# A change to a kernel

A Trainium2 kernel in Tile. Each change is traced through the code before it is run; then its result is given, and at the end why.

## The inputs

The reference program's inputs, by name, type and shape:

~~~text
L0_attn_x: float32 [4, 1024, 128]
L0_attn_W_in: float32 [128, 512]
L0_attn_conv_w: float32 [256, 4]
L0_attn_conv_b: float32 [256]
L0_attn_W_xproj: float32 [256, 40]
L0_attn_W_dt: float32 [8, 256]
L0_attn_b_dt: float32 [256]
L0_attn_A_log: float32 [256, 16]
L0_attn_D: float32 [256]
L0_attn_W_out: float32 [256, 128]
L0_ffn_wg: float32 [128, 8]
L0_ffn_w1: float32 [8, 128, 512]
L0_ffn_b1: float32 [8, 512]
L0_ffn_w2: float32 [8, 512, 128]
L0_ffn_b2: float32 [8, 128]
L1_attn_Wq: float32 [128, 128]
L1_attn_Wk: float32 [128, 128]
L1_attn_Wv: float32 [128, 128]
L1_attn_Wo: float32 [128, 128]
L1_attn_Wf1: float32 [128, 8]
L1_attn_Wf2: float32 [8, 128]
L1_attn_Wg1: float32 [128, 8]
L1_attn_Wg2: float32 [8, 128]
L1_attn_norm_weight: float32 [128]
L1_ffn_phi_w: float32 [2048, 128]
L1_ffn_phi_b: float32 [2048]
L1_ffn_expert_w: float32 [64, 128, 128]
L1_ffn_expert_b: float32 [64, 128]
~~~

## The kernel

This version passes the check below. Parts that the changes do not touch are left out, as marked.

~~~python
from contextlib import ExitStack
import concourse.bass as bass
import concourse.tile as tile
from concourse import mybir
from concourse._compat import with_exitstack
from concourse.masks import make_identity, make_upper_triangular
F32 = mybir.dt.float32
I32 = mybir.dt.int32
AF = mybir.ActivationFunctionType
ALU = mybir.AluOpType
AX = mybir.AxisListType
PSUM = bass.MemoryType.PSUM
DRAM = bass.MemoryType.DRAM
P = 128
B, S, D = 4, 1024, 128
T = B * S
NT = T // P
EPS = 1e-5
E, K, H, CAP = 8, 2, 512, 1024
NHC = H // P
NSLOT = E * CAP
NSB = NSLOT // P
DI, DS, DC, DR = 256, 16, 4, 8
NC = DI // P
NE, PS = 64, 32
NS = NE * PS
NSC = NS // P
NH, HD = 16, 8
COLS = {}
# ... lines 30 to 42 left out
NCOLS = _n
@with_exitstack
def macaron_kernel(ctx: ExitStack, tc: tile.TileContext, a: dict, out: bass.AP):
    nc = tc.nc
    const = ctx.enter_context(tc.tile_pool(name="const", bufs=1))
    small = ctx.enter_context(tc.tile_pool(name="small", bufs=2))
    dram = ctx.enter_context(tc.tile_pool(name="dram", bufs=1, space=DRAM))
    x = const.tile([P, NT, D], F32, name="x")
# ... lines 51 to 53 left out
    def load(name, shape, pool=const):
        t = pool.tile(shape, F32, name=name, tag=name)
        nc.scalar.dma_start(out=t, in_=a[name])
        return t
    cols = load("cols", [P, NCOLS])
    wg = load("wg", [D, E])
    ident = const.tile([P, P], F32, name="ident")
    make_identity(nc, ident)
    eps_t = const.tile([P, 1], F32, name="eps_t")
    nc.gpsimd.memset(eps_t, EPS)
    def ln_stats():
        mv = small.tile([P, NT, 2], F32, name="mv")
        for j in range(NT):
            st = small.tile([P, 6], F32, name="st", bufs=4)
            nc.vector.bn_stats(st, x[:, j, :])
            nc.vector.bn_aggr(mv[:, j, :], st)
        rstd = small.tile([P, NT], F32, name="rstd")
        nc.scalar.activation(rstd, mv[:, :, 1], AF.Sqrt, bias=eps_t)
        nc.vector.reciprocal(rstd, rstd)
        return mv, rstd
    def ln_apply(dst, j, mv, rstd):
        nc.vector.tensor_scalar(
            dst, x[:, j, :], mv[:, j, 0:1], rstd[:, j : j + 1], ALU.subtract, ALU.mult
        )
    def moe_layer(w1, w2, b2, tag):
        xn_d = dram.tile([T, D], F32, name=f"xn_d{tag}")
        eo_d = dram.tile([NSLOT, D], F32, name=f"eo_d{tag}")
        mv, rstd = ln_stats()
        with ExitStack() as s:
            rp = s.enter_context(tc.tile_pool(name=f"route{tag}", bufs=1))
            idx = rp.tile([P, NSB], I32, name="idx")
            slot_i = rp.tile([P, K, NT], I32, name="slot_i")
            gate = rp.tile([P, K, NT], F32, name="gate")
            with ExitStack() as s1:
                tp = s1.enter_context(tc.tile_pool(name=f"rtmp{tag}", bufs=1))
                wk = s1.enter_context(tc.tile_pool(name=f"rwork{tag}", bufs=3))
                ps = s1.enter_context(tc.tile_pool(name=f"rps{tag}", bufs=2, space=PSUM))
                ps1 = s1.enter_context(tc.tile_pool(name=f"rps1{tag}", bufs=1, space=PSUM))
                tri = tp.tile([P, P], F32, name="tri")
                make_upper_triangular(nc, tri, val=1.0, diag=False)
                ones = tp.tile([P, P], F32, name="ones")
                nc.gpsimd.memset(ones, 1.0)
                iota = tp.tile([P, P], F32, name="iota")
# ... lines 97 to 100 left out
                tok = tp.tile([P, NT], F32, name="tok")
# ... lines 102 to 105 left out
                rev = tp.tile([P, E], F32, name="rev")
# ... lines 107 to 110 left out
                keep = tp.tile([P, E, K * NT], F32, name="keep")
                nc.gpsimd.memset(keep, 1.0)
                nc.gpsimd.memset(keep[:, :, 0:1], 0.0)
                lg = ps1.tile([P, NT, E], F32, name="lg")
                xn_v = xn_d.rearrange("(j p) d -> p j d", p=P)
                for j in range(0, NT, 4):
                    xn = wk.tile([P, 4, D], F32, name="xn")
                    pt = ps.tile([P, 4, P], F32, name="pt")
# ... lines 119 to 122 left out
                    xT = wk.tile([P, 4, P], F32, name="xT")
# ... lines 124 to 128 left out
                sc = tp.tile([P, NT, E], F32, name="sc")
                m = tp.tile([P, K, NT], F32, name="m")
                t1 = tp.tile([P, NT], F32, name="t1")
# ... lines 132 to 142 left out
                mask = tp.tile([P, E, K, NT], F32, name="mask")
                ei = tp.tile([P, K, NT], F32, name="ei")
                eq = tp.tile([P, NT, E], F32, name="eq")
# ... lines 146 to 165 left out
                pre = ps1.tile([P, E * K * NT], F32, name="pre")
                nc.tensor.matmul(pre, tri, mask_f, start=True, stop=True)
                tot_p = ps1.tile([P, E * K * NT], F32, name="tot_p")
                nc.tensor.matmul(tot_p, ones, mask_f, start=True, stop=True)
                tot = tp.tile([P, E * K * NT], F32, name="tot")
                nc.scalar.copy(tot, tot_p)
                pos = tp.tile([P, E * K * NT], F32, name="pos")
# ... lines 173 to 178 left out
                loc = tp.tile([P, K * NT], F32, name="loc")
# ... lines 180 to 182 left out
                valid = tp.tile([P, K * NT], F32, name="valid")
                nc.vector.tensor_scalar(valid, loc, float(CAP), None, ALU.is_lt)
                nc.vector.tensor_scalar(loc, loc, float(CAP - 1), None, ALU.min)
                slot = tp.tile([P, K * NT], F32, name="slot")
# ... lines 187 to 191 left out
                t2 = tp.tile([P, NT], F32, name="t2")
# ... lines 193 to 200 left out
                sd = tp.tile([P, K * NT], F32, name="sd")
# ... lines 202 to 205 left out
                sd_i = tp.tile([P, K * NT], I32, name="sd_i")
                nc.vector.tensor_copy(sd_i, sd)
                hl_i = tp.tile([P, 2, K * NT], I32, name="hl_i")
# ... lines 209 to 214 left out
                hl = tp.tile([P, 2, K * NT], F32, name="hl")
                nc.vector.tensor_copy(hl, hl_i)
                inv = ps1.tile([P, NSB], F32, name="inv")
                for c in range(K * NT):
                    lo = wk.tile([P, P], F32, name="lo")
# ... lines 220 to 222 left out
                    hi = wk.tile([P, NSB], F32, name="hi")
# ... lines 224 to 231 left out
            with ExitStack() as s1:
                gp = s1.enter_context(tc.tile_pool(name=f"gath{tag}", bufs=8))
                wk = s1.enter_context(tc.tile_pool(name=f"ework{tag}", bufs=2))
                ps = s1.enter_context(tc.tile_pool(name=f"eps{tag}", bufs=2, space=PSUM))
                psh = s1.enter_context(tc.tile_pool(name=f"epsh{tag}", bufs=3, space=PSUM))
                eo_v = eo_d.rearrange("(c p) d -> p c d", p=P)
                for blk in range(NSB // 4):
                    e = blk * 4 * P // CAP
                    pt = ps.tile([P, 4, P], F32, name="pt")
                    for i in range(4):
                        c = blk * 4 + i
                        g = gp.tile([P, D], F32, name="g")
# ... lines 244 to 252 left out
                    dT = wk.tile([P, 4 * P], F32, name="dT")
                    nc.vector.tensor_copy(dT, pt.rearrange("p i q -> p (i q)"))
                    hT = wk.tile([P, NHC, 4 * P], F32, name="hT")
                    for hc in range(NHC):
                        ph = psh.tile([P, 4 * P], F32, name="ph")
# ... lines 258 to 264 left out
                    po = ps.tile([P, 4, D], F32, name="po")
# ... lines 266 to 274 left out
                    eo = wk.tile([P, 4, D], F32, name="eo", bufs=3)
# ... lines 276 to 279 left out
                for j in range(NT):
                    for k in range(K):
                        g = gp.tile([P, D], F32, name="r")
# ... lines 283 to 294 left out
    def mamba_layer():
        mv, rstd = ln_stats()
        with ExitStack() as s:
            wp = s.enter_context(tc.tile_pool(name="mw", bufs=1))
            bp = s.enter_context(tc.tile_pool(name="mb", bufs=1))
            wk = s.enter_context(tc.tile_pool(name="mwork", bufs=2))
            ps = s.enter_context(tc.tile_pool(name="mps", bufs=2, space=PSUM))
            psb = s.enter_context(tc.tile_pool(name="mpsb", bufs=2, space=PSUM))
            psy = s.enter_context(tc.tile_pool(name="mpsy", bufs=1, space=PSUM))
# ... lines 304 to 306 left out
            w_out = load("w_out", [P, NC, D], wp)
            def col(name, c):
                i = COLS[name].start + c
                return cols[:, i : i + 1]
            A = wp.tile([P, NC * DS], F32, name="A")
            nc.scalar.activation(A, cols[:, COLS["A_log"]], AF.Exp)
            nc.vector.tensor_scalar(A, A, -1.0, None, ALU.mult)
            for b in range(B):
                xT = bp.tile([P, S], F32, name="xT")
                for j in range(0, S // P, 4):
                    pt = ps.tile([P, 4, P], F32, name="pt", tag="mm")
                    for i in range(4):
                        xn = wk.tile([P, D], F32, name="xn", bufs=4)
# ... lines 320 to 324 left out
                up = bp.tile([P, NC, DC - 1 + S], F32, name="up")
                nc.gpsimd.memset(up[:, :, 0 : DC - 1], 0.0)
                zs = bp.tile([P, NC, S], F32, name="zs")
                uc = bp.tile([P, NC, S], F32, name="uc")
                for q in range(2 * NC):
                    c = q % NC
                    for h in range(2):
                        pu = ps.tile([P, 512], F32, name="pu", tag="mm")
# ... lines 333 to 354 left out
                dt = bp.tile([DR, S], F32, name="dt")
                Bm = bp.tile([DS, S], F32, name="Bm")
                Cm = bp.tile([DS, S], F32, name="Cm")
                for h in range(2):
                    hs = slice(h * 512, (h + 1) * 512)
                    for dst, o, n in ((dt, 0, DR), (Bm, DR, DS), (Cm, DR + DS, DS)):
                        pp = ps.tile([P, 512], F32, name="pp", tag="mm")
                        for c in range(NC):
                            nc.tensor.matmul(
                                pp[:n, :], w_x[:, c, o : o + n], uc[:, c, hs],
                                start=(c == 0), stop=(c == NC - 1),
                            )
                        nc.scalar.copy(dst[:, hs], pp[:n, :])
                delta = bp.tile([P, NC, S], F32, name="delta")
                du = bp.tile([P, NC, S], F32, name="du")
                vs, es, ws, ls = [], [], [], []
                for c in range(NC):
                    v = wk.tile([P, S], F32, name="v", tag="dA", bufs=3)
                    e = wk.tile([P, S], F32, name="e", tag="dBu")
                    for h in range(2):
                        hs = slice(h * 512, (h + 1) * 512)
                        pd = ps.tile([P, 512], F32, name="pd", tag="mm")
                        nc.tensor.matmul(
                            pd, w_dt[:, c * P : (c + 1) * P], dt[:, hs],
                            start=True, stop=True,
                        )
                        nc.scalar.activation(
                            v[:, hs], pd, AF.Identity, bias=col("b_dt", c)
                        )
                        nc.scalar.activation(e[:, hs], pd, AF.Abs, bias=col("b_dt", c))
                    vs.append(v)
                    es.append(e)
                for c in range(NC):
                    nc.scalar.activation(es[c], es[c], AF.Exp, scale=-1.0)
                for c in range(NC):
                    w = wk.tile([P, S], F32, name="w", tag="h", bufs=3)
                    nc.vector.tensor_scalar(w, es[c], 1.0, None, ALU.add)
                    l = wk.tile([P, S], F32, name="l", tag="hc")
                    nc.scalar.activation(l, w, AF.Ln)
                    nc.vector.scalar_tensor_tensor(
                        w, w, -1.0, es[c], ALU.add, ALU.subtract
                    )
                    ws.append(w)
                    ls.append(l)
                for c in range(NC):
                    nc.scalar.activation(es[c], ls[c], AF.Exp, scale=-1.0)
                    nc.vector.tensor_tensor(ws[c], ws[c], es[c], ALU.mult)
                    nc.vector.tensor_tensor(ls[c], ls[c], ws[c], ALU.subtract)
                    nc.vector.scalar_tensor_tensor(
                        delta[:, c, :], vs[c], 0.0, ls[c], ALU.max, ALU.add
                    )
                    nc.vector.tensor_tensor(
                        du[:, c, :], delta[:, c, :], uc[:, c, :], ALU.mult
                    )
                py = psy.tile([P, NC, S], F32, name="py")
                for n in range(DS):
                    bcs = []
                    for src, nm in ((Bm, "Bs"), (Cm, "Cs")):
                        t = wk.tile([P, S], F32, name=nm)
                        for h in range(2):
                            hs = slice(h * 512, (h + 1) * 512)
                            pb = psb.tile([P, 512], F32, name="pb")
                            nc.tensor.matmul(
                                pb, ident[:DS, n : n + 1].to_broadcast([DS, P]),
                                src[:, hs], start=True, stop=True,
                            )
                            nc.scalar.copy(t[:, hs], pb)
                        bcs.append(t)
                    Bs, Cs = bcs
                    for c in range(NC):
                        dA = wk.tile([P, S], F32, name="dA", tag="dA", bufs=3)
                        nc.scalar.activation(
                            dA, delta[:, c, :], AF.Exp,
                            scale=A[:, c * DS + n : c * DS + n + 1],
                        )
                        dBu = wk.tile([P, S], F32, name="dBu", tag="dBu")
                        nc.vector.tensor_tensor(dBu, du[:, c, :], Bs, ALU.mult)
                        hst = wk.tile([P, S], F32, name="hst", tag="h", bufs=3)
                        nc.vector.tensor_tensor_scan(
                            hst, dA, dBu, 0.0, ALU.mult, ALU.add
                        )
                        hc = wk.tile([P, S], F32, name="hc", tag="hc")
                        nc.gpsimd.tensor_tensor(hc, hst, Cs, ALU.mult)
                        for h in range(2):
                            hs = slice(h * 512, (h + 1) * 512)
                            nc.tensor.matmul(
                                py[:, c, hs], ident, hc[:, hs],
                                start=(n == 0), stop=(n == DS - 1),
                            )
                for c in range(NC):
                    nc.vector.scalar_tensor_tensor(
                        uc[:, c, :], uc[:, c, :], col("D", c), py[:, c, :],
                        ALU.mult, ALU.add,
                    )
                    nc.vector.tensor_tensor(
                        zs[:, c, :], zs[:, c, :], uc[:, c, :], ALU.mult
                    )
                for j in range(0, S // P, 4):
                    po = ps.tile([P, 4, D], F32, name="po", tag="mm")
                    for i in range(4):
                        ts = slice((j + i) * P, (j + i + 1) * P)
                        for c in range(NC):
                            nc.tensor.matmul(
                                po[:, i, :], zs[:, c, ts], w_out[:, c, :],
                                start=(c == 0), stop=(c == NC - 1),
                            )
                    jj = b * (S // P) + j
                    nc.vector.tensor_tensor(
                        x[:, jj : jj + 4, :], x[:, jj : jj + 4, :], po, ALU.add
                    )
    def soft_layer(phiT, phib, ew, eb, tag, last=False):
        mv, rstd = ln_stats()
        with ExitStack() as s:
            sp = s.enter_context(tc.tile_pool(name=f"soft{tag}", bufs=1))
            xT = sp.tile([P, T], F32, name="xT")
            yt = sp.tile([P, NSC, D], F32, name="yt")
            smod = sp.tile([P, 4, PS], F32, name="smod")
            sm0 = sp.tile([P, PS], F32, name="sm0")
            nc.vector.tensor_reduce(
                sm0, ident.rearrange("p (g s) -> p s g", s=PS), AX.X, ALU.add
            )
            nc.vector.tensor_copy(smod, sm0.unsqueeze(1).to_broadcast([P, 4, PS]))
            with ExitStack() as s1:
                mp = s1.enter_context(tc.tile_pool(name=f"smid{tag}", bufs=1))
                xs = mp.tile([P, NS], F32, name="xs")
                with ExitStack() as s2:
                    d1 = s2.enter_context(tc.tile_pool(name=f"sd{tag}", bufs=2))
                    xnp = s2.enter_context(tc.tile_pool(name=f"sxn{tag}", bufs=3))
                    psx = s2.enter_context(
                        tc.tile_pool(name=f"spsx{tag}", bufs=1, space=PSUM)
                    )
                    ps = s2.enter_context(
                        tc.tile_pool(name=f"sps{tag}", bufs=2, space=PSUM)
                    )
                    px = psx.tile([P, NS], F32, name="px")
                    HS = NS // 2
                    NG = HS // PS
                    for j0 in range(0, NT, 4):
                        xn = xnp.tile([P, 4, D], F32, name="xn")
                        pt = ps.tile([P, HS], F32, name="pt", tag="l")
                        for i in range(4):
                            ln_apply(xn[:, i, :], j0 + i, mv, rstd)
                            nc.tensor.transpose(
                                pt[:, i * P : (i + 1) * P], xn[:, i, :], ident
                            )
                        nc.scalar.copy(xT[:, j0 * P : (j0 + 4) * P], pt[:, : 4 * P])
                        for i in range(4):
                            j = j0 + i
                            for hf in range(2):
                                l = ps.tile([P, HS], F32, name="l", tag="l")
                                for q in range(2):
                                    o = hf * HS + q * 512
                                    lq = l[:, q * 512 : (q + 1) * 512]
                                    nc.tensor.matmul(
                                        lq, xT[:, j * P : (j + 1) * P],
                                        phiT[:, o : o + 512], start=True, stop=False,
                                    )
                                    nc.tensor.matmul(
                                        lq, ident[:, 0:1].to_broadcast([P, P]),
                                        phib[:, o : o + 512], start=False, stop=True,
                                    )
                                l3 = l.rearrange("p (n s) -> p n s", s=PS)
                                mx = d1.tile([P, NG], F32, name="mx")
                                nc.vector.tensor_reduce(mx, l3, AX.X, ALU.max)
                                ex = d1.tile([P, NG, PS], F32, name="ex")
                                bc = [P, NG, PS]
                                nc.vector.tensor_tensor(
                                    ex, l3, mx.unsqueeze(2).to_broadcast(bc), ALU.subtract
                                )
                                nc.scalar.activation(ex, ex, AF.Exp)
                                sm = d1.tile([P, NG], F32, name="sm")
                                nc.vector.tensor_reduce(sm, ex, AX.X, ALU.add)
                                nc.vector.reciprocal(sm, sm)
                                dm = d1.tile([P, NG, PS], F32, name="dm")
                                nc.gpsimd.tensor_tensor(
                                    dm, ex, sm.unsqueeze(2).to_broadcast(bc), ALU.mult
                                )
                                dmf = dm.rearrange("p n s -> p (n s)")
                                for q in range(2):
                                    o = hf * HS + q * 512
                                    nc.tensor.matmul(
                                        px[:, o : o + 512], xn[:, i, :],
                                        dmf[:, q * 512 : (q + 1) * 512],
                                        start=(j == 0), stop=(j == NT - 1),
                                    )
                    for q in range(4):
                        qs = slice(q * 512, (q + 1) * 512)
                        nc.vector.tensor_scalar(
                            xs[:, qs], px[:, qs], -33000.0, 65000.0, ALU.max, ALU.min
                        )
                ps = s1.enter_context(tc.tile_pool(name=f"smps{tag}", bufs=2, space=PSUM))
                xt = mp.tile([P, NSC, D], F32, name="xt")
                smv = mp.tile([P, NSC, 2], F32, name="smv")
                for c in range(0, NSC, 4):
                    pt = ps.tile([P, 4, P], F32, name="pt")
                    for i in range(4):
                        nc.tensor.transpose(
                            pt[:, i, :], xs[:, (c + i) * P : (c + i + 1) * P], ident
                        )
                    nc.scalar.copy(xt[:, c : c + 4, :], pt)
                    for i in range(4):
                        st = small.tile([P, 6], F32, name="st", bufs=4)
                        nc.vector.bn_stats(st, xt[:, c + i, :])
                        nc.vector.bn_aggr(smv[:, c + i, :], st)
                srs = mp.tile([P, NSC], F32, name="srs")
                nc.scalar.activation(srs, smv[:, :, 1], AF.Sqrt, bias=eps_t)
                nc.vector.reciprocal(srs, srs)
                for c in range(0, NSC, 4):
                    pt = ps.tile([P, 4, P], F32, name="pt")
# ... lines 564 to 570 left out
                    for i in range(4):
                        nc.tensor.transpose(pt[:, i, :], xt[:, c + i, :], ident)
                    xq = mp.tile([P, 4 * P], F32, name="xq", bufs=2)
                    nc.vector.tensor_copy(xq, pt.rearrange("p i q -> p (i q)"))
                    pe = ps.tile([P, 4, D], F32, name="pe")
                    for i in range(4):
                        for g in range(4):
                            o = i * P + g * PS
                            nc.tensor.matmul(
                                pe[g * PS : (g + 1) * PS, i, :], xq[:, o : o + PS],
                                ew[:, (c + i) * 4 + g, :], start=True, stop=True,
                            )
                    nc.vector.tensor_tensor(
                        yt[:, c : c + 4, :], pe, eb[:, c : c + 4, :], ALU.add
                    )
            with ExitStack() as s1:
                lp = s1.enter_context(tc.tile_pool(name=f"sl{tag}", bufs=2))
                wk = s1.enter_context(tc.tile_pool(name=f"swk{tag}", bufs=2))
                psl = s1.enter_context(tc.tile_pool(name=f"spl{tag}", bufs=3, space=PSUM))
                psm = s1.enter_context(tc.tile_pool(name=f"spm{tag}", bufs=3, space=PSUM))
                psy = s1.enter_context(tc.tile_pool(name=f"spy{tag}", bufs=2, space=PSUM))
                TB = 512
                out_v = out.rearrange("b (j p) d -> p (b j) d", p=P)
                for t in range(T // TB):
                    L = lp.tile([P, NSC, TB], F32, name="L")
                    for c in range(NSC):
                        pl = psl.tile([P, TB], F32, name="pl")
                        nc.tensor.matmul(
                            pl, phiT[:, c * P : (c + 1) * P], xT[:, t * TB : (t + 1) * TB],
                            start=True, stop=True,
                        )
                        i = COLS["phi_b"].start + c
                        nc.scalar.activation(
                            L[:, c, :], pl, AF.Identity, bias=cols[:, i : i + 1]
                        )
                    mx = wk.tile([P, TB], F32, name="mx")
# ... lines 607 to 609 left out
                    pt = psm.tile([P, 4, P], F32, name="pt", tag="m")
                    for i in range(4):
                        nc.tensor.transpose(pt[:, i, :], mx[:, i * P : (i + 1) * P], ident)
                    m4 = wk.tile([P, 4, PS], F32, name="m4")
                    nc.vector.tensor_reduce(
                        m4, pt.rearrange("p i (g s) -> p i s g", s=PS), AX.X, ALU.max
                    )
                    mr = wk.tile([P, 4, 4, PS], F32, name="mr")
                    nc.vector.tensor_copy(
                        mr, m4.unsqueeze(2).to_broadcast([P, 4, 4, PS])
                    )
                    pm = psm.tile([P, TB], F32, name="pm", tag="m")
                    for i in range(4):
                        nc.tensor.matmul(
                            pm[:, i * P : (i + 1) * P],
                            mr[:, i, :, :].rearrange("p g s -> p (g s)"),
                            ident, start=True, stop=True,
                        )
                    mb = wk.tile([P, TB], F32, name="mb")
                    nc.scalar.copy(mb, pm)
                    for c in range(0, NSC, 4):
                        L4 = L[:, c : c + 4, :]
                        nc.gpsimd.tensor_tensor(
                            L4, L4, mb.unsqueeze(1).to_broadcast([P, 4, TB]), ALU.subtract
                        )
                        nc.scalar.activation(L4, L4, AF.Exp)
                    dn = wk.tile([P, TB], F32, name="dn")
                    nc.vector.tensor_reduce(
                        dn, L.rearrange("p c t -> p t c"), AX.X, ALU.add
                    )
                    pd = psm.tile([P, TB], F32, name="pd", tag="m")
                    nc.tensor.matmul(
                        pd, smod.rearrange("p g s -> p (g s)"), dn, start=True, stop=True
                    )
                    rd = wk.tile([P, TB], F32, name="rd")
                    nc.vector.reciprocal(rd, pd)
                    py = psy.tile([P, TB], F32, name="py")
                    for c in range(0, NSC, 4):
                        L4 = L[:, c : c + 4, :]
                        nc.vector.tensor_tensor(
                            L4, L4, rd.unsqueeze(1).to_broadcast([P, 4, TB]), ALU.mult
                        )
                        for i in range(4):
                            nc.tensor.matmul(
                                py, yt[:, c + i, :], L[:, c + i, :],
                                start=(c + i == 0), stop=(c + i == NSC - 1),
                            )
                    yT = wk.tile([P, TB], F32, name="yT")
                    nc.scalar.copy(yT, py)
                    po = psm.tile([P, 4, P], F32, name="po", tag="m")
                    for i in range(4):
                        nc.tensor.transpose(po[:, i, :], yT[:, i * P : (i + 1) * P], ident)
                    x4 = x[:, t * 4 : t * 4 + 4, :]
                    nc.vector.scalar_tensor_tensor(
                        x4, po, 0.5, x4, ALU.mult, ALU.add
                    )
                    if last:
                        nc.sync.dma_start(out=out_v[:, t * 4 : t * 4 + 4, :], in_=x4)
    def gla_layer():
        mv, rstd = ln_stats()
        with ExitStack() as s:
            wp = s.enter_context(tc.tile_pool(name="gw", bufs=1))
            bp = s.enter_context(tc.tile_pool(name="gb", bufs=2))
            wk = s.enter_context(tc.tile_pool(name="gwork", bufs=2))
            ps = s.enter_context(tc.tile_pool(name="gps", bufs=2, space=PSUM))
            psv = s.enter_context(tc.tile_pool(name="gpsv", bufs=2, space=PSUM))
            pso = s.enter_context(tc.tile_pool(name="gpso", bufs=2, space=PSUM))
            wqkvo = load("wqkvo", [D, 4, D], wp)
            wfg1 = load("wfg1", [D, 2, HD], wp)
            wfg2 = load("wfg2", [HD, 2, D], wp)
            wvb = wp.tile([D, HD, NH, HD], F32, name="wvb")
            wv = wqkvo[:, 2, :].rearrange("e (h v) -> e h v", v=HD)
            for v in range(HD):
                nc.gpsimd.tensor_copy(
                    wvb[:, v, :, :], wv[:, :, v : v + 1].to_broadcast([D, NH, HD])
                )
            blk = wp.tile([P, NH, HD], F32, name="blk")
            nc.gpsimd.memset(blk, 1.0)
            nc.gpsimd.affine_select(
                out=blk, in_=blk, pattern=[[-HD, NH], [0, HD]],
                compare_op=ALU.is_ge, fill=0.0, base=0, channel_multiplier=1,
            )
            nc.gpsimd.affine_select(
                out=blk, in_=blk, pattern=[[HD, NH], [0, HD]],
                compare_op=ALU.is_ge, fill=0.0, base=HD - 1, channel_multiplier=-1,
            )
            sel = wp.tile([P, HD, NH, HD], F32, name="sel")
            nc.gpsimd.memset(sel, 0.0)
            for v in range(HD):
                nc.gpsimd.tensor_copy(sel[:, v, :, v : v + 1], blk[:, :, v : v + 1])
            nw = cols[:, COLS["norm_w"]]
            for b in range(B):
                xT = bp.tile([P, S], F32, name="xT")
                for j in range(0, S // P, 4):
                    pt = ps.tile([P, 4, P], F32, name="pt", tag="mm")
                    for i in range(4):
                        xn = wk.tile([P, D], F32, name="xn", bufs=4)
                        ln_apply(xn, b * (S // P) + j + i, mv, rstd)
                        nc.tensor.transpose(pt[:, i, :], xn, ident)
                    nc.scalar.copy(
                        xT[:, j * P : (j + 4) * P], pt.rearrange("p i q -> p (i q)")
                    )
                qk = bp.tile([P, 2, S], F32, name="qk")
                fg = bp.tile([P, 2, S], F32, name="fg")
                for h in range(2):
                    hs = slice(h * 512, (h + 1) * 512)
                    for i in range(2):
                        pq = ps.tile([P, 512], F32, name="pq", tag="mm")
                        nc.tensor.matmul(
                            pq, wqkvo[:, i, :], xT[:, hs], start=True, stop=True
                        )
                        sg = wk.tile([P, 512], F32, name="sg")
                        nc.scalar.activation(sg, pq, AF.Sigmoid)
                        nc.vector.tensor_tensor(qk[:, i, hs], pq, sg, ALU.mult)
                    for i in range(2):
                        p1 = ps.tile([P, 512], F32, name="p1", tag="mm")
                        nc.tensor.matmul(
                            p1[:HD, :], wfg1[:, i, :], xT[:, hs], start=True, stop=True
                        )
                        lr = wk.tile([HD, 512], F32, name="lr")
                        nc.scalar.copy(lr, p1[:HD, :])
                        p2 = ps.tile([P, 512], F32, name="p2", tag="mm")
                        nc.tensor.matmul(p2, wfg2[:, i, :], lr, start=True, stop=True)
                        nc.scalar.activation(fg[:, i, hs], p2, AF.Sigmoid)
                po = pso.tile([P, S], F32, name="po")
                for v in range(HD):
                    kv = wk.tile([P, S], F32, name="kv")
                    for h in range(2):
                        hs = slice(h * 512, (h + 1) * 512)
                        pv = psv.tile([P, 512], F32, name="pv")
                        nc.tensor.matmul(
                            pv, wvb[:, v, :, :].rearrange("e h k -> e (h k)"), xT[:, hs],
                            start=True, stop=True,
                        )
                        nc.vector.tensor_tensor(kv[:, hs], pv, qk[:, 1, hs], ALU.mult)
                    st = wk.tile([P, S], F32, name="st")
                    nc.vector.tensor_tensor_scan(
                        st, fg[:, 0, :], kv, 0.0, ALU.mult, ALU.add
                    )
                    qs = wk.tile([P, S], F32, name="qs")
                    nc.gpsimd.tensor_tensor(qs, st, qk[:, 0, :], ALU.mult)
                    for h in range(2):
                        hs = slice(h * 512, (h + 1) * 512)
                        nc.tensor.matmul(
                            po[:, hs], sel[:, v, :, :].rearrange("p h w -> p (h w)"),
                            qs[:, hs], start=(v == 0), stop=(v == HD - 1),
                        )
                for h in range(2):
                    hs = slice(h * 512, (h + 1) * 512)
                    og = wk.tile([P, 512], F32, name="og")
                    nc.vector.scalar_tensor_tensor(
                        og, po[:, hs], HD ** -0.5, fg[:, 1, hs], ALU.mult, ALU.mult
                    )
                    sq = wk.tile([P, 512], F32, name="sq")
                    nc.scalar.activation(sq, og, AF.Square)
                    pm = ps.tile([P, 512], F32, name="pm", tag="mm")
                    nc.tensor.matmul(
                        pm, blk.rearrange("p h v -> p (h v)"), sq, start=True, stop=True
                    )
                    rn = wk.tile([P, 512], F32, name="rn")
                    nc.scalar.activation(rn, pm, AF.Sqrt, bias=eps_t, scale=1.0 / HD)
                    nc.vector.reciprocal(rn, rn)
                    nc.vector.scalar_tensor_tensor(
                        og, og, nw, rn, ALU.mult, ALU.mult
                    )
                    py = ps.tile([P, 4, D], F32, name="py", tag="mm")
                    for i in range(4):
                        nc.tensor.matmul(
                            py[:, i, :], og[:, i * P : (i + 1) * P], wqkvo[:, 3, :],
                            start=True, stop=True,
                        )
                    jj = b * (S // P) + h * 4
                    nc.vector.tensor_tensor(
                        x[:, jj : jj + 4, :], x[:, jj : jj + 4, :], py, ALU.add
                    )
    wst = ExitStack()
    wpool = wst.enter_context(tc.tile_pool(name="moew", bufs=1))
    w1 = load("w1", [D, E, H], wpool)
    w2 = load("w2", [P, E, NHC, D], wpool)
    b2 = wpool.tile([P, E, D], F32, name="b2")
# ... lines 790 to 794 left out
    spool = ctx.enter_context(tc.tile_pool(name="softw", bufs=1, side="right"))
    phiT = load("phiT", [D, NS], spool)
    phib = spool.tile([P, NS], F32, name="phib")
    nc.scalar.dma_start(out=phib, in_=a["phib"].partition_broadcast(P))
    ew = load("ew", [D, NE, D], spool)
    eb = spool.tile([P, NSC, D], F32, name="eb")
# ... lines 801 to 808 left out
    gla_layer()
    soft_layer(phiT, phib, ew, eb, "b", last=True)
def kernel(**inputs):
    import numpy as np
# ... lines 813 to 815 left out
    ac = np.ascontiguousarray
    def per_partition(v):
        v = v.reshape((-1, P) + v.shape[1:])
        return np.moveaxis(v, 1, 0).reshape(P, -1)
# ... lines 820 to 829 left out
    arrays = {
# ... lines 831 to 843 left out
        "eb": i["L1_ffn_expert_b"].reshape(NSC, 4, D).transpose(1, 0, 2).reshape(4, -1),
        "wqkvo": np.stack(
            [i["L1_attn_W" + n] for n in ("q", "k", "v", "o")], axis=1
        ),
        "wfg1": np.stack([i["L1_attn_Wf1"], i["L1_attn_Wg1"]], axis=1),
        "wfg2": np.stack([i["L1_attn_Wf2"], i["L1_attn_Wg2"]], axis=1),
    }
    arrays = {f"in_{n}": ac(v) for n, v in arrays.items()}
    nc = bacc.Bacc("TRN2", target_bir_lowering=False, num_devices=1)
    args = {
        n[3:]: nc.dram_tensor(
# ... lines 855 to 858 left out
    out = nc.dram_tensor("out", (B, S, D), F32, kind="ExternalOutput").ap()
# ... lines 860 to 864 left out
~~~

## The check

Each version is built for the chip and then run in the instruction-level simulator with its race detector on. The run must end, and the outputs must be finite and agree with the reference within bounds. A version can fail by a data race, a semaphore race, a deadlock, NaN or inf, wrong values, a read of memory that it has not written, or a refusal by the build. The simulator fills memory that was never written with NaN and refuses most reads of bytes that still belong to an earlier tile. Tile gives a tile its slot at its first write; tiles of one tag take their slots in the order in which the code first writes them, while other ready work may be reordered; a deadlock over slots is found when the kernel is built. The race detector takes semaphore waits and drains, with what follows from them, as order. Queue order serves between TensorE's matmuls and transposes, except in the row-tile case below; on another engine it does not order a compute instruction's write after an earlier compute instruction's read, whatever the distance. It also counts as data races, when nothing orders them, two engines on one PSUM bank and 32-partition quadrant, reads included; two matmuls from different row tiles of one tiling mode into one bank and quadrant; and two Pool instructions in which different Q7 cores both read or both write the same 16 partitions, the cores being counted from each operand's start partition. A wait on an engine's compute instruction covers its earlier compute instructions. Most reads of SBUF or PSUM bytes last written under another tensor's name are refused, padding included.

## Change 1, to the kernel above

~~~diff
--- before.py
+++ after.py
@@ -667,13 +667,16 @@
                         nc.sync.dma_start(out=out_v[:, t * 4 : t * 4 + 4, :], in_=x4)
     def gla_layer():
         mv, rstd = ln_stats()
+        nmr = small.tile([P, NT], F32, name="nmr")
+        nc.vector.scalar_tensor_tensor(nmr, mv[:, :, 0], -1.0, rstd, ALU.mult, ALU.mult)
         with ExitStack() as s:
             wp = s.enter_context(tc.tile_pool(name="gw", bufs=1))
             bp = s.enter_context(tc.tile_pool(name="gb", bufs=2))
-            wk = s.enter_context(tc.tile_pool(name="gwork", bufs=2))
+            wk = s.enter_context(tc.tile_pool(name="gwork", bufs=3))
             ps = s.enter_context(tc.tile_pool(name="gps", bufs=2, space=PSUM))
             psv = s.enter_context(tc.tile_pool(name="gpsv", bufs=2, space=PSUM))
-            pso = s.enter_context(tc.tile_pool(name="gpso", bufs=2, space=PSUM))
+            psf = s.enter_context(tc.tile_pool(name="gpsf", bufs=1, space=PSUM))
+            pso = s.enter_context(tc.tile_pool(name="gpso", bufs=1, space=PSUM))
             wqkvo = load("wqkvo", [D, 4, D], wp)
             wfg1 = load("wfg1", [D, 2, HD], wp)
             wfg2 = load("wfg2", [HD, 2, D], wp)
@@ -697,20 +700,35 @@
             nc.gpsimd.memset(sel, 0.0)
             for v in range(HD):
                 nc.gpsimd.tensor_copy(sel[:, v, :, v : v + 1], blk[:, :, v : v + 1])
+            hsel = wp.tile([P, 4, 32], F32, name="hsel")
+            nc.gpsimd.memset(hsel, 0.0)
+            nc.gpsimd.tensor_copy(
+                hsel[:, :, :NH], blk[:, :, 0].unsqueeze(1).to_broadcast([P, 4, NH])
+            )
+            hback = wp.tile([P, P], F32, name="hback")
+            ph = ps.tile([P, P], F32, name="ph", tag="mm")
+            nc.tensor.transpose(ph, hsel.rearrange("p q h -> p (q h)"), ident)
+            nc.scalar.copy(hback, ph)
             nw = cols[:, COLS["norm_w"]]
-            for b in range(B):
+            def prologue(b, r):
                 xT = bp.tile([P, S], F32, name="xT")
                 for j in range(0, S // P, 4):
                     pt = ps.tile([P, 4, P], F32, name="pt", tag="mm")
                     for i in range(4):
+                        g = b * (S // P) + j + i
                         xn = wk.tile([P, D], F32, name="xn", bufs=4)
-                        ln_apply(xn, b * (S // P) + j + i, mv, rstd)
+                        nc.scalar.activation(
+                            xn, x[:, g, :], AF.Identity, bias=nmr[:, g : g + 1],
+                            scale=rstd[:, g : g + 1],
+                        )
                         nc.tensor.transpose(pt[:, i, :], xn, ident)
                     nc.scalar.copy(
                         xT[:, j * P : (j + 4) * P], pt.rearrange("p i q -> p (i q)")
                     )
+                yield
                 qk = bp.tile([P, 2, S], F32, name="qk")
-                fg = bp.tile([P, 2, S], F32, name="fg")
+                og_g = bp.tile([P, S], F32, name="og_g")
+                lf = bp.tile([HD, S], F32, name="lf")
                 for h in range(2):
                     hs = slice(h * 512, (h + 1) * 512)
                     for i in range(2):
@@ -721,16 +739,75 @@
                         sg = wk.tile([P, 512], F32, name="sg")
                         nc.scalar.activation(sg, pq, AF.Sigmoid)
                         nc.vector.tensor_tensor(qk[:, i, hs], pq, sg, ALU.mult)
+                    yield
+                for h in range(2):
+                    hs = slice(h * 512, (h + 1) * 512)
                     for i in range(2):
                         p1 = ps.tile([P, 512], F32, name="p1", tag="mm")
                         nc.tensor.matmul(
                             p1[:HD, :], wfg1[:, i, :], xT[:, hs], start=True, stop=True
                         )
+                        if i == 0:
+                            nc.scalar.copy(lf[:, hs], p1[:HD, :])
+                            continue
                         lr = wk.tile([HD, 512], F32, name="lr")
                         nc.scalar.copy(lr, p1[:HD, :])
                         p2 = ps.tile([P, 512], F32, name="p2", tag="mm")
-                        nc.tensor.matmul(p2, wfg2[:, i, :], lr, start=True, stop=True)
-                        nc.scalar.activation(fg[:, i, hs], p2, AF.Sigmoid)
+                        nc.tensor.matmul(p2, wfg2[:, 1, :], lr, start=True, stop=True)
+                        nc.scalar.activation(og_g[:, hs], p2, AF.Sigmoid)
+                    yield
+                r.update(xT=xT, qk=qk, og_g=og_g, lf=lf)
+                yield
+            def epilogue(b, po, og_g):
+                for h in range(2):
+                    hs = slice(h * 512, (h + 1) * 512)
+                    og = wk.tile([P, 512], F32, name="og")
+                    nc.vector.scalar_tensor_tensor(
+                        og, po[:, hs], HD ** -0.5, og_g[:, hs], ALU.mult, ALU.mult
+                    )
+                    sq = wk.tile([P, 512], F32, name="sq")
+                    nc.scalar.activation(sq, og, AF.Square)
+                    pm = ps.tile([P, P], F32, name="pm", tag="mm")
+                    for i in range(4):
+                        nc.tensor.matmul(
+                            pm[i * 32 : (i + 1) * 32, :], hsel[:, i, :],
+                            sq[:, i * P : (i + 1) * P], start=True, stop=True,
+                        )
+                    rn = wk.tile([P, P], F32, name="rn")
+                    nc.scalar.activation(rn, pm, AF.Sqrt, bias=eps_t, scale=1.0 / HD)
+                    nc.vector.reciprocal(rn, rn)
+                    pr = ps.tile([P, 512], F32, name="pr", tag="mm")
+                    for i in range(4):
+                        nc.tensor.matmul(
+                            pr[:, i * P : (i + 1) * P], hback[i * 32 : (i + 1) * 32, :],
+                            rn[i * 32 : (i + 1) * 32, :], start=True, stop=True,
+                        )
+                    nc.vector.scalar_tensor_tensor(
+                        og, og, nw, pr, ALU.mult, ALU.mult
+                    )
+                    py = ps.tile([P, 4, D], F32, name="py", tag="mm")
+                    for i in range(4):
+                        nc.tensor.matmul(
+                            py[:, i, :], og[:, i * P : (i + 1) * P], wqkvo[:, 3, :],
+                            start=True, stop=True,
+                        )
+                    jj = b * (S // P) + h * 4
+                    nc.vector.tensor_tensor(
+                        x[:, jj : jj + 4, :], x[:, jj : jj + 4, :], py, ALU.add
+                    )
+            cur = {}
+            for _ in prologue(0, cur):
+                pass
+            for b in range(B):
+                xT, qk, og_g, lf = (cur[k] for k in ("xT", "qk", "og_g", "lf"))
+                cur = {}
+                gen = prologue(b + 1, cur) if b + 1 < B else iter(())
+                fg = psf.tile([P, S], F32, name="fg")
+                for h in range(2):
+                    hs = slice(h * 512, (h + 1) * 512)
+                    p2 = ps.tile([P, 512], F32, name="p2", tag="mm")
+                    nc.tensor.matmul(p2, wfg2[:, 0, :], lf[:, hs], start=True, stop=True)
+                    nc.scalar.activation(fg[:, hs], p2, AF.Sigmoid)
                 po = pso.tile([P, S], F32, name="po")
                 for v in range(HD):
                     kv = wk.tile([P, S], F32, name="kv")
@@ -743,9 +820,7 @@
                         )
                         nc.vector.tensor_tensor(kv[:, hs], pv, qk[:, 1, hs], ALU.mult)
                     st = wk.tile([P, S], F32, name="st")
-                    nc.vector.tensor_tensor_scan(
-                        st, fg[:, 0, :], kv, 0.0, ALU.mult, ALU.add
-                    )
+                    nc.vector.tensor_tensor_scan(st, fg, kv, 0.0, ALU.mult, ALU.add)
                     qs = wk.tile([P, S], F32, name="qs")
                     nc.gpsimd.tensor_tensor(qs, st, qk[:, 0, :], ALU.mult)
                     for h in range(2):
@@ -754,34 +829,8 @@
                             po[:, hs], sel[:, v, :, :].rearrange("p h w -> p (h w)"),
                             qs[:, hs], start=(v == 0), stop=(v == HD - 1),
                         )
-                for h in range(2):
-                    hs = slice(h * 512, (h + 1) * 512)
-                    og = wk.tile([P, 512], F32, name="og")
-                    nc.vector.scalar_tensor_tensor(
-                        og, po[:, hs], HD ** -0.5, fg[:, 1, hs], ALU.mult, ALU.mult
-                    )
-                    sq = wk.tile([P, 512], F32, name="sq")
-                    nc.scalar.activation(sq, og, AF.Square)
-                    pm = ps.tile([P, 512], F32, name="pm", tag="mm")
-                    nc.tensor.matmul(
-                        pm, blk.rearrange("p h v -> p (h v)"), sq, start=True, stop=True
-                    )
-                    rn = wk.tile([P, 512], F32, name="rn")
-                    nc.scalar.activation(rn, pm, AF.Sqrt, bias=eps_t, scale=1.0 / HD)
-                    nc.vector.reciprocal(rn, rn)
-                    nc.vector.scalar_tensor_tensor(
-                        og, og, nw, rn, ALU.mult, ALU.mult
-                    )
-                    py = ps.tile([P, 4, D], F32, name="py", tag="mm")
-                    for i in range(4):
-                        nc.tensor.matmul(
-                            py[:, i, :], og[:, i * P : (i + 1) * P], wqkvo[:, 3, :],
-                            start=True, stop=True,
-                        )
-                    jj = b * (S // P) + h * 4
-                    nc.vector.tensor_tensor(
-                        x[:, jj : jj + 4, :], x[:, jj : jj + 4, :], py, ALU.add
-                    )
+                    next(gen, None)
+                epilogue(b, po, og_g)
     wst = ExitStack()
     wpool = wst.enter_context(tc.tile_pool(name="moew", bufs=1))
     w1 = load("w1", [D, E, H], wpool)
~~~

### Trace

1. The diff, hunk by hunk.
- Hunk 1: adds `nmr` [128,32] in `small`; `gwork` bufs 2→3; new PSUM pool `gpsf` bufs=1; `gpso` bufs 2→1.
- Hunk 2: adds `hsel` [128,4,32], `hback` [128,128], `ph` (tag "mm"); the batch head becomes the generator `prologue`; layer norm moves to ScalarE; SBUF `fg` is replaced by `og_g` and `lf`.
- Hunk 3: splits the gate loop; adds `epilogue` with `pm` [128,128] written per quadrant, `rn` [128,128] and `pr` [128,512] (tag "mm"); the new batch loop puts `fg` [128,1024] in PSUM.
- Hunk 4: the scan reads `fg` whole.
- Hunk 5: removes the old tail; adds `next(gen, None)` per `v` and the `epilogue` call.

2. Does PSUM fit? A bank is 2 KiB per partition and there are 8. Tag "mm" has a largest tile of 512 fp32: 1 bank × 2 = 2. `pv`: 1 × 2 = 2. `fg`: 4096 B = 2 banks × 1. `po`: 2 banks × 1. The total is 8, or 16384 B of 16384 B, the same as the earlier 2+2+4. It fits exactly.

3. Does SBUF fit? Bytes per partition follow.
- `gwork` at bufs=3: xn 4×512 = 2 KiB; sg, lr, og, sq 4×3×2 KiB = 24; kv, st, qs 3×3×4 KiB = 36; rn 1.5. Total 63.5 KiB, against 46 KiB before.
- `gb`: xT 4 + qk 8 + og_g 4 + lf 4 = 20, × 2 = 40 KiB, unchanged.
- `gw`: about 14 KiB with the new 1 KiB.
- Resident: `x` 16, `softw` 8+8+32+8 = 56 KiB, plus about 2 KiB of small items.
The sum is near 192 KiB against about 208. The closing of `wst` lies in omitted lines (partly left out: kernel). With `moew` still open (36 KiB), the passing version would have needed about 209 KiB, so it is taken as closed. The margin is above 5 KiB.

4. Is the layer norm the same? `nmr = (mean × -1) × rstd`. The activation gives `x × rstd + nmr`, which is `(x − mean) × rstd`. `g` runs 0..7 for b=0 and 24..31 for b=3, inside NT=32. Scale and bias are [128,1] SBUF operands. `prologue(b+1)` reads x tiles 8(b+1)..8(b+1)+7, while `epilogue(b)` writes 8b..8b+7, so the ranges are disjoint.

5. Does each prologue finish before `cur` is read? The yields are 1 after xT, 2 in the qk loop, 2 in the gate loop and 1 after `r.update`, six in all. `next` runs 8 times (v=0..7). The sixth call, at v=5, executes `r.update`; v=6 exhausts the generator and v=7 returns None. For b=3, `iter(())` is used. `cur` is full at each loop head.

6. Can the slots deadlock? `gb` has 2 slots per tag. Batch b+1's xT is written during batch b's loop and needs batch b−1's slot, whose last reader is the `pv` matmul at v=7 of batch b−1, earlier in program order. `og_g(b−1)` is released by `epilogue(b−1)`, before `og_g(b+1)` is written at v=3. `fg(b+1)` waits on the scan at v=7 of b, and `po(b+1)` waits on the `og` reads in `epilogue(b)`; both come earlier. In "mm", each of pm, pr, py, pq, p1 and p2 is consumed before the tile two allocations later is written. No cycle appears.

7. Is `fg` legal in PSUM? ScalarE writes fp32, `activation(fg[:, hs], p2, AF.Sigmoid)`, into a bank other than `p2`'s. The scan has one PSUM tensor input, `fg`, with `kv` in SBUF, which respects the limit of one. Both halves are written before the first scan. These are two engines on one tile, and Tile orders them. `lf[:, hs]` is written for both h at `i == 0`.

8. Who writes `hsel` and `hback`? `memset(hsel, 0.0)` covers all 128 columns. The copy then sets `hsel[p,q,h] = blk[p,h,0]`, which is 1 where 8h ≤ p ≤ 8h+7, for h<16. All these Pool operands start at partition 0, so each Q7 core keeps to its own 16 partitions. The transpose fills `ph` whole, giving `hback[32q+h, p] = hsel[p,q,h]`. Nothing unwritten is read.

9. The `pm` matmuls. The stationary operand `hsel[:, i, :]` is K=128, M=32, and the output starts at partitions 0, 32, 64 and 96. These are column tiles: one bank, four different quadrants. The Trainium skill, "PSUM — Partial Sum Buffer", allows different column tiles on one bank, and each `start=True` clears only its own quadrant. Rows h≥16 of each quadrant receive 0, so `rn` there is 1/sqrt(1e-5) ≈ 316, which is finite. `hback` is zero on those rows, so they add nothing. All 128 partitions of `pm` are written.

10. The `pr` matmuls: `matmul(pr[:, i*P:(i+1)*P], hback[i*32:(i+1)*32, :], rn[i*32:(i+1)*32, :], ...)`.
- i=0: operands on partitions 0–31; output bytes 0–511 of the bank, partitions 0–127.
- i=1: operands on 32–63; bytes 512–1023.
- i=2: operands on 64–95; bytes 1024–1535.
- i=3: operands on 96–127; bytes 1536–2047.
The values are right: `pr[p, 128i+t]` is the inverse norm of p's head at token 128i+t. The question is placement. The Trainium skill, "TensorE: Matmul & The Clock Gate", says the row tile comes from the operands' start partition, and that K=32 matmuls in distinct row groups run concurrently. The four matmuls therefore sit in row tiles 0, 32, 64 and 96 of one tiling mode (K=32, M=128). `pr` is 512 fp32, exactly one bank, and each matmul writes all four quadrants.

11. Does anything order them? All four depend on `reciprocal(rn, rn)`. A wait for it ahead of i=0 says nothing about i=0 completing before i=1 starts. They are neighbours on TensorE with no instruction between them. Tile gives two TensorE writes queue order only, and the check does not accept queue order across row tiles. Disjoint columns do not help, since the conflict is counted per bank and quadrant. The first pair, i=0 and i=1 at b=0, h=0, is a PSUM bank conflict on every schedule.

12. The remaining places. A start partition of 96 is among the listed tile positions (0/32/64/96), so no printed rule refuses i=3. `scalar_tensor_tensor(og, og, nw, pr, ...)` has one PSUM input. The `py` matmuls and the update of `x` keep their indices: `jj` is 0, 4, … 28. The removed tail held no explicit waits; Tile regenerates its dependencies from the new accesses.

13. Weighing. The PSUM sum, slot order, generator count, initialisation and arithmetic all close. The SBUF sum rests partly on omitted lines but shows about 16 KiB to spare. The one certain fault is the four `pr` matmuls writing one bank from four row tiles, met in the first epilogue. A refusal of that pattern at build time is possible but is not shown by any printed line. The forecast is a data race on the bank of `pr`.

Verdict before the run: it fails with a data race (chance of passing: 6 in 100).

### Result

The version failed with a data race.

~~~text
PsumBankConflict: PSUM bank conflict (core 0): PE WRITE(pr_9694) and the earlier PE WRITE(pr_9694) both use PSUM bank 1, partitions 0-31, and nothing orders them: the earlier instruction is PE instruction #2687 and engine PE is only synchronized with PE instructions through #2684. PSUM collision: two Tensor Engine matmuls from different row tiles (stationary operands at SBUF partitions 0 and 32, tiling mode 32x128) write the same PSUM bank quadrant (partitions 0-127 and 0-127) without ordering. The PE array runs different row tiles of one tiling mode concurrently; on trn2 this is NRT error 1004 (PSUM_COLLISION) at 4 or more fp32 columns per matmul and silently wrong sums at 1-2 columns.
Prior Instruction I-9695 :  PE Matmult wait:S[DVE_49]>=1780 out=[dt.float32@pr_9694_set:[[512, 128], [1, 128]]] in=[dt.float32@rn_9691_set:[[128, 32], [1, 128]], dt.float32@hback_9422_set:[[128, 32], [1, 128]]] start_tensor_calc=True stop_tensor_calc=True tile_size=(32, 128) tile_position=(0, 0) 
Current Instruction I-9696 :  PE Matmult out=[dt.float32@pr_9694_set+128:[[512, 128], [1, 128]]] in=[dt.float32@rn_9691_set+4096:[[128, 32], [1, 128]], dt.float32@hback_9422_set+4096:[[128, 32], [1, 128]]] start_tensor_calc=True stop_tensor_calc=True tile_size=(32, 128) tile_position=(32, 0) 
~~~

## Trying a fix

Steps 10 and 11 found this. I-9695 and I-9696 are the `pr` matmuls for `i` = 0 and 1, at `tile_position` (0, 0) and (32, 0), colliding in bank 1. The repair must keep all four on one row tile, because no bank is free to separate them.

~~~diff
--- before.py
+++ after.py
@@ -706,8 +706,12 @@
                 hsel[:, :, :NH], blk[:, :, 0].unsqueeze(1).to_broadcast([P, 4, NH])
             )
-            hback = wp.tile([P, P], F32, name="hback")
+            hback = wp.tile([P, 4, P], F32, name="hback")
+            nc.gpsimd.memset(hback, 0.0)
             ph = ps.tile([P, P], F32, name="ph", tag="mm")
             nc.tensor.transpose(ph, hsel.rearrange("p q h -> p (q h)"), ident)
-            nc.scalar.copy(hback, ph)
+            for i in range(4):
+                nc.scalar.copy(
+                    hback[i * 32 : (i + 1) * 32, i, :], ph[i * 32 : (i + 1) * 32, :]
+                )
             nw = cols[:, COLS["norm_w"]]
             def prologue(b, r):
@@ -780,6 +784,6 @@
                     for i in range(4):
                         nc.tensor.matmul(
-                            pr[:, i * P : (i + 1) * P], hback[i * 32 : (i + 1) * 32, :],
-                            rn[i * 32 : (i + 1) * 32, :], start=True, stop=True,
+                            pr[:, i * P : (i + 1) * P], hback[:, i, :],
+                            rn, start=True, stop=True,
                         )
                     nc.vector.scalar_tensor_tensor(
~~~

Each `pr` matmul now contracts all 128 partitions, so all four use one full-height row tile and queue order serves. `hback[:, i, :]` is zero outside quadrant `i`; the other rows of `rn` are finite, so they add zero. `hback` grows from 512 to 2048 bytes per partition, likely inside the spare SBUF. PSUM is unchanged. A fault later in the new pipeline, hidden so far, remains the main risk. Chance of passing: 88 in 100.

The patched version passed the check.

The pass confirms the row-tile cause and the masked `hback`; the patched version was not run on a chip. The patch cures the fault. It gives up the concurrent K=32 row tiles and spends 1536 more bytes per partition; the rest of the change stands. "The repair must keep all four on one row tile" is too strong, since a completion wait between the matmuls would also order them. The SBUF forecast rested on left-out lines.

## Why change 1 failed

The deciding rule, in the message and in the Trainium skill, "PSUM — Partial Sum Buffer", is that different row tiles of one tiling mode may not write one bank and quadrant unsynchronised. Before the change, four `py[:, i, :]` matmuls also shared one bank, but their operands span 128 partitions, so queue order served. A chip would be harmed: message and skill agree on error 1004 at 4 or more columns, and these write 128 (not run on a chip).

The trace in hindsight. One figure is off: the `gw` tiles of step 3 add up to about 12.6 KiB, not 14, so the passing version with `moew` open would need about 208 KiB, which alone does not show `moew` closed. Steps 10 and 11 decided the case and hold. Step 3 rested on left-out lines for the closing of `wst`; the build succeeding settles that SBUF fits. It also settles step 13's doubt about a refusal, step 12's start partition 96, step 2's eight banks and step 6's slot order. The patched version keeps the layer norm, the generator, `fg` in PSUM and the `pm` column tiles, and its pass bears out steps 4, 5, 7 and 9 in the simulator.

To carry over. When a change slices matmul operands at partitions 0, 32, 64 or 96, check whether the resulting row tiles write one PSUM bank and quadrant with no completion wait between them. Disjoint columns and TensorE queue order do not separate them.
